# A change to a kernel

A Trainium2 kernel in raw Bass. Each change is traced through the code before it is run; then its result is given, and at the end why.

## The inputs

The reference program's inputs, by name, type and shape:

~~~text
x: float32 [16, 128, 128]
ctx_1024: float32 [16, 128, 128]
L0_xattn_Wq: float32 [16, 128, 64]
L0_xattn_Wk: float32 [16, 128, 64]
L0_xattn_Wv: float32 [16, 128, 64]
L0_xattn_Wo: float32 [1024, 128]
L0_ffn_w_gate: float32 [352, 128]
L0_ffn_w_up: float32 [352, 128]
L0_ffn_w_down: float32 [128, 352]
L1_xattn_Wq: float32 [128, 1024]
L1_xattn_Wk: float32 [128, 1024]
L1_xattn_Wv: float32 [128, 1024]
L1_xattn_Wk_ip: float32 [128, 1024]
L1_xattn_Wv_ip: float32 [128, 1024]
L1_xattn_Wo: float32 [1024, 128]
L1_xattn_bo: float32 [128]
L1_ffn_rw1: float32 [128, 512]
L1_ffn_rb1: float32 [512]
L1_ffn_rw2: float32 [512, 8]
L1_ffn_rb2: float32 [8]
L1_ffn_w1: float32 [8, 128, 512]
L1_ffn_b1: float32 [8, 512]
L1_ffn_w2: float32 [8, 512, 128]
L1_ffn_b2: float32 [8, 128]
~~~

## The kernel

This version passes the check below. Parts that the changes do not touch are left out, as marked.

~~~python
from contextlib import ExitStack
import concourse.bass as bass
from concourse import mybir
ALU = mybir.AluOpType
ACT = mybir.ActivationFunctionType
AX_X = mybir.AxisListType.X
F32 = mybir.dt.float32
F32R = mybir.dt.float32r
I32 = mybir.dt.int32
U32 = mybir.dt.uint32
P = 128
B, S, D = 16, 128, 128
H, HD = 16, 64
INNER = H * HD
PAIR = 2
GROUPS = B // PAIR
HB = 4
BLOCKS = H // HB
STEPS = BLOCKS * 2
# ... lines 20 to 24 left out
E, HID, TOPK = 8, 512, 2
KT_HID = HID // P
QUAD = 4
QUADS = B // QUAD
# ... lines 29 to 32 left out
FFN_REST = (2 * PAIR * FF + 2 * 3 * PAIR * FF // QB + 4 * PAIR * D + 4 * FF + len(FT) * D
            + PAIR * FF + PAIR * len(FT) * S + 2 * 8) - E * KT_HID * D
L1_W = {"Wq": 0, "Wk": 1024, "Wv": 2048, "Wk_ip": 3072, "Wv_ip": 4096}
L1_COLS = 5 * 1024
MOE_COLS = HID + E * HID
def build_program(nc, x, ctx_in, L0_Wq, L0_Wk, L0_Wv, L0_Wo, w_gate, w_up, w_down,
                  L1_Wq, L1_Wk, L1_Wv, L1_Wk_ip, L1_Wv_ip, L1_Wo, L1_bo,
                  rw1, rb1, rw2, rb2, w1, b1, w2, b2, out):
    keep = ExitStack()
    def sem(name):
        return keep.enter_context(nc.semaphore(name))
    def sbuf(name, shape, dt=F32, mem=None):
        return (mem or keep).enter_context(nc.sbuf_tensor(name, shape, dt))
    def psum_banks(names, mem):
        return [mem.enter_context(nc.psum_tensor(n, [P, 512], F32)) for n in names]
    with keep:
        x_sb = sbuf("x_sb", [P, B, D])
        ctxT_hi = sbuf("ctxT_hi", [P, GROUPS, S, PAIR], F32R)
        ctxT_lo = sbuf("ctxT_lo", [P, GROUPS, S, PAIR], F32R)
        xnT_hi = sbuf("xnT_hi", [P, B, S], F32R)
        xnT_lo = sbuf("xnT_lo", [P, B, S], F32R)
        ident = sbuf("ident", [P, P])
        minus_half = sbuf("minus_half", [P, B])
# ... lines 56 to 59 left out
        fsq = sbuf("fsq", [P, PAIR, D])
        fz = sbuf("fz", [P, PAIR, D])
        ones_row = sbuf("ones_row", [1, P])
        iota_e = sbuf("iota_e", [P, E])
        mem = ExitStack()
        Wo = [sbuf("Wo0", [P, INNER // P, D], F32, mem), None]
        l0_hi = sbuf("l0_hi", [P, 3, INNER], F32R, mem)
        l0_lo = sbuf("l0_lo", [P, 3, INNER], F32R, mem)
        causal = sbuf("causal", [P, S], F32, mem)
        mem.close()
        moe_hi = sbuf("moe_hi", [P, MOE_COLS], F32R)
        moe_lo = sbuf("moe_lo", [P, MOE_COLS], F32R)
# ... lines 72 to 79 stand in the diff
        rb2_bc = sbuf("rb2_bc", [P, E])
        b2_sb = sbuf("b2_sb", [E, D])
        mem = ExitStack()
        NQ = PAIR * FF
        q_xn = sbuf("q_xn", [P, NQ], F32, mem)
        q_c = sbuf("q_c", [P, NQ], F32, mem)
        q_scale = [sbuf(f"q_scale{i}", [P, 3, NQ // QB], F32, mem) for i in range(2)]
        fx = sbuf("fx", [P, PAIR, D], F32, mem)
        fy = sbuf("fy", [P, PAIR, D], F32, mem)
# ... lines 89 to 92 left out
        dnT = sbuf("dnT", [P, len(FT), D], F32, mem)
        over = ExitStack()
        fw_raw = sbuf("fw_raw", [P, 2, len(FT), P], F32, over)
        dw_raw = sbuf("dw_raw", [P, FF], F32, over)
        over.close()
        silu_h = sbuf("silu_h", [P, PAIR, FF], F32, mem)
        hqT = sbuf("hqT", [P, PAIR, len(FT), S], F32, mem)
# ... lines 100 to 105 stand in the diff
        stats = sbuf("stats", [P, B, 6], F32, mem)
        mean_var = sbuf("mean_var", [P, B, 2], F32, mem)
        w_raw = [sbuf(f"w_raw{i}", [P, INNER], F32, mem) for i in range(3)]
        ctx_sb = sbuf("ctx_sb", [P, B, D], F32, mem)
        xn_sb = [sbuf(f"xn_sb{i}", [P, QUAD, D], F32, mem) for i in range(2)]
        mem.close()
        mem = ExitStack()
# ... lines 113 to 116 left out
        probs = [sbuf(f"probs{i}", [P, HB, S], F32, mem) for i in range(2)]
        probsT = [sbuf(f"probsT{i}", [P, HB, S], F32, mem) for i in range(4)]
        headsT = sbuf("headsT", [P, PAIR, TILES, S], F32, mem)
        st_hi = [sbuf(f"st_hi{i}", [P, PAIR, S], F32R, mem) for i in range(2)]
        st_lo = [sbuf(f"st_lo{i}", [P, PAIR, S], F32R, mem) for i in range(2)]
        neg_max = sbuf("neg_max", [P, 4, 2, HB], F32, mem)
        sums = sbuf("sums", [P, 4, 2, HB], F32, mem)
# ... lines 124 to 130 stand in the diff
        idx_f = sbuf("idx_f", [P, B, TOPK], F32, mem)
# ... lines 132 to 139 stand in the diff
        mem.close()
        mem = ExitStack()
        ps_scores = psum_banks(["ps_s0", "ps_s1"], mem)
        ps_proj = psum_banks(["ps_j0", "ps_j1"], mem)
        ps_pT, ps_heads = psum_banks(["ps_t", "ps_h"], mem)
        pf = psum_banks(["pf0", "pf1"], mem)
        mem.close()
        mem = ExitStack()
# ... lines 148 to 153 stand in the diff
        s_w0 = [sem(f"w0_loaded{i}") for i in range(3)]
        s_big1 = sem("l1_raw_loaded")
        s_small = sem("small_loaded")
        s_const = sem("constants")
        s_split0_hi = sem("l0_hi_ready")
        s_split0_lo = sem("l0_lo_ready")
        s_ctxp = sem("ctx_transposed")
        s_ctx_hi = sem("ctx_hi_ready")
        s_ctx_lo = sem("ctx_lo_ready")
        s_split1 = sem("l1_split")
        s_fz = sem("ffn_pad_zeroed")
        s_fw = sem("ffn_w_loaded")
        s_bigm = sem("moe_raw_loaded")
        s_w2 = sem("w2_loaded")
        s_splitm = sem("moe_split")
        s_out = sem("out_stored")
        class Chain:
            def __init__(self, eng, name):
                self.eng, self.sem, self.n = eng, sem(name), 0
            def rebase(self, n):
                self.n = n
            def mark(self, ins):
                ins.then_inc(self.sem, 1)
                self.n = self.n + 1
            def need(self):
                self.eng.wait_ge(self.sem, self.n)
            def link(self, ins):
                ins.then_inc(self.sem, 1)
                self.n = self.n + 1
                self.eng.wait_ge(self.sem, self.n)
        def wait_pos(eng, s, n):
            if not isinstance(n, int) or n > 0:
                eng.wait_ge(s, n)
        def norm_sems(l):
            return {k: sem(f"norm{l}_{k}") for k in ("stats", "rstd", "xn", "xnT", "hi", "lo")}
        NS = {0: norm_sems(0)}
        norm_chain = [sem("norm0_chain")]
        def norm_stats(dve, l):
            chain_sem = norm_chain[l]
            for b in range(B):
                ins = nc.vector.bn_stats(stats[:, b, :], x_sb[:, b, :])
            ins.then_inc(chain_sem, 1)
            dve.wait_ge(chain_sem, 1)
            for b in range(B):
# ... lines 198 to 200 left out
            nc.vector.tensor_scalar(rstd[:, :], mean_var[:, :, 1], EPS, None, ALU.add).then_inc(NS[l]["stats"], 1)
        def norm_low(dve, l):
            with dve.Fori(0, QUADS // 2) as r:
                for j in range(2):
                    q = 2 * r + j
                    dve.wait_ge(NS[l]["hi"], q + 1)
                    nc.vector.tensor_tensor(xnT_lo[:, bass.ds(q * QUAD, QUAD), :],
                                            pn[j][:, :].rearrange("p (b s) -> p b s", b=QUAD),
                                            xnT_hi[:, bass.ds(q * QUAD, QUAD), :].bitcast(F32),
                                            ALU.subtract).then_inc(NS[l]["lo"], 1)
        def norm_gpsimd(pool, l):
# ... lines 212 to 214 left out
            nc.gpsimd.tensor_tensor(shift[:, :], mean_var[:, :, 0], rstd[:, :], ALU.mult).then_inc(NS[l]["rstd"], 1)
            pool.wait_ge(NS[l]["rstd"], 2)
            nc.gpsimd.tensor_scalar(shift[:, :], shift[:, :], -1.0, None, ALU.mult).then_inc(NS[l]["rstd"], 1)
        def norm_scalar(act, l):
            act.wait_ge(NS[l]["rstd"], 3)
            with act.Fori(0, QUADS // 2) as r:
                for j in range(2):
                    q = 2 * r + j
                    for b in range(QUAD):
                        ins = nc.scalar.activation(xn_sb[j][:, b, :], x_sb[:, bass.ds(q * QUAD + b, 1), :],
                                                   ACT.Identity, bias=shift[:, bass.ds(q * QUAD + b, 1)],
                                                   scale=rstd[:, bass.ds(q * QUAD + b, 1)])
                    ins.then_inc(NS[l]["xn"], 1)
                for j in range(2):
                    q = 2 * r + j
                    act.wait_ge(NS[l]["xnT"], q + 1)
                    nc.scalar.activation(xnT_hi[:, bass.ds(q * QUAD, QUAD), :],
                                         pn[j][:, :].rearrange("p (b s) -> p b s", b=QUAD),
                                         ACT.Copy).then_inc(NS[l]["hi"], 1)
        def norm_tensor(pe, l):
            def quad(q, j):
                pe.wait_ge(NS[l]["xn"], q + 1)
                wait_pos(pe, NS[l]["lo"], q - 1)
                for b in range(QUAD):
                    ins = nc.tensor.transpose(pn[j][:, b * S:(b + 1) * S], xn_sb[j][:, b, :], ident[:, :])
                ins.then_inc(NS[l]["xnT"], 1)
            for j in range(2):
                quad(j, j)
            with pe.Fori(1, QUADS // 2) as r:
                for j in range(2):
                    quad(2 * r + j, j)
        SS = {k: sem(k) for k in
              ("scores_ready", "masked", "shifted", "exp_ready", "sums_ready", "probs_ready", "pT_ready",
               "pT_copied", "heads_ready", "heads_copied", "out_ready", "x_updated", "q_ready", "k_ready",
               "v_ready", "q_copied", "k_copied", "v_copied", "ctx_staged", "max_ready", "sum_ready",
# ... lines 250 to 252 left out
        NG = 2 * GROUPS
# ... lines 254 to 287 left out
        def three_pass(pe, psum, w, w_cols, act_hi, act_lo, start=True, stop=True):
            hi, lo = w
            nc.tensor.matmul(psum, lo[:, w_cols], act_hi, start=start, stop=False)
            nc.tensor.matmul(psum, hi[:, w_cols], act_lo, start=False, stop=False)
            return nc.tensor.matmul(psum, hi[:, w_cols], act_hi, start=False, stop=stop)
        def trunk_tensor(pe):
            def project_q(m, g, hb, lay):
                wait_pos(pe, SS["k_copied"], m)
                bank = ps_proj[(3 * hb + 1) % 2]
# ... lines 297 to 301 left out
            def project_k(m, g, hb, lay):
                wait_pos(pe, SS["v_copied"], m - 1)
                bank = ps_proj[(3 * hb) % 2]
# ... lines 305 to 310 left out
            def project_v(m, G, hb, lay, last):
# ... lines 312 to 314 left out
                bank = ps_proj[(3 * hb) % 2]
# ... lines 316 to 324 left out
                ins.then_inc(SS["v_ready"], 1)
# ... lines 326 to 394 left out
            def step(G, g, s, lay, prev, first=False, last=False, nxt=None, f=None):
# ... lines 396 to 452 left out
                if s % 2 == 1 and (s >= 5 or not first) and s < STEPS + 4:
# ... lines 454 to 467 left out
                    ins.then_inc(SS["out_ready"], 1)
# ... lines 469 to 472 left out
        def trunk_scalar(act):
# ... lines 474 to 478 left out
            def copy_k(m, hb):
                act.wait_ge(SS["k_ready"], m + 1)
                nc.scalar.activation(KT[hb % 2][:, :, :, :],
                                     ps_proj[(3 * hb) % 2][:, :].rearrange("p (t s b) -> p t b s", t=TILES, b=PAIR),
                                     ACT.Copy).then_inc(SS["k_copied"], 1)
            def weights_slot(s):
                if s in (3, 5):
                    i = s // 2 - 1
                    act.wait_ge(SS["wT_ready"], i + 1)
                    nc.scalar.activation(guT_hi[:, i, :], pf[i][:, 0:FF], ACT.Copy).then_inc(SS["w_hi"], 1)
# ... lines 489 to 500 left out
            def high(g, bank, name):
                act.wait_ge(SS["t" + name], g + 1)
                nc.scalar.activation(xnT_hi[:, bass.ds(g * PAIR, PAIR), :],
                                     bank[:, 0:PAIR * S].rearrange("p (b s) -> p b s", b=PAIR),
                                     ACT.Copy).then_inc(SS["hi" + name], 1)
# ... lines 506 to 514 left out
            def slot(s, n, a, c, d):
                if s == 0 and a is not None:
                    act.wait_ge(SS["tA"], a + 1)
                    wait_pos(act, SS["up"], a)
                    nc.scalar.activation(fqT_hi[:, :, :].rearrange("p b s -> p (b s)"), pf[0][:, 0:PAIR * S],
                                         ACT.Copy).then_inc(SS["hiA"], 1)
                if s == 2 and c is not None:
                    for b in range(PAIR):
# ... lines 523 to 527 left out
                        nc.scalar.activation(hqT[0:FT[2][1], b, 2, :], pf[b][0:FT[2][1], 2 * S:3 * S],
                                             ACT.Copy).then_inc(SS["hT_copied"], 1)
# ... lines 530 to 537 left out
            def step(G, g, s, lay, prev, first=False, last=False, nxt=None, f=None):
# ... lines 539 to 545 left out
                if s < STEPS:
                    if par == 0 and (hb + 1 < BLOCKS or not last):
                        copy_k(m + 1, (hb + 1) % BLOCKS)
                    if par == 1:
                        act.wait_ge(SS["v_ready"], m + 1)
                        wait_pos(act, SS["heads_ready"], m - 1)
                        nc.scalar.activation(V[hb % 2][:, :, :].rearrange("p b d -> p (b d)"),
                                             ps_proj[(3 * hb) % 2][:, :], ACT.Copy).then_inc(SS["v_copied"], 1)
# ... lines 554 to 559 left out
                if (s >= 2 or not first) and s - 2 < STEPS:
                    act.wait_ge(SS["pT_ready"], n - 1)
                    wait_pos(act, SS["heads_ready"], G * BLOCKS + (s - 6) // 2 + 1)
                    nc.scalar.activation(probsT[(s - 2) % 4][:, :, :].rearrange("p h s -> p (h s)"),
                                         ps_pT[:, :], ACT.Copy).then_inc(SS["pT_copied"], 1)
                if s % 2 == 0 and (s >= 4 or not first) and s < STEPS + 4:
                    mr = G * BLOCKS + (s - 4) // 2
                    act.wait_ge(SS["heads_ready"], mr + 1)
                    wait_pos(act, SS["out_ready"], mr)
                    nc.scalar.activation(headsT[:, :, :, :].rearrange("p b t s -> p (b t s)"),
                                         ps_heads[:, :], ACT.Copy).then_inc(SS["heads_copied"], 1)
# ... lines 571 to 576 left out
        def trunk_vector(dve):
            chain, count = Chain(dve, "t_chain"), {}
            def update_x(mr, g):
                dve.wait_ge(SS["out_ready"], mr + 1)
                wait_pos(dve, SS["x_updated"], mr)
                xs = x_sb[:, bass.ds(g * PAIR, PAIR), :]
                nc.vector.tensor_tensor(xs, ps_heads[:, 0:PAIR * D].rearrange("p (b d) -> p b d", b=PAIR), xs,
                                        ALU.add).then_inc(SS["x_updated"], 1)
# ... lines 585 to 622 left out
            def weights_slot(s, part):
# ... lines 624 to 647 left out
                if (s, part) in ((4, 2), (6, 2)):
                    i = s // 2 - 2
                    dve.wait_ge(SS["w_hi"], i + 1)
                    nc.vector.tensor_tensor(guT_lo[:, i, :], pf[i][:, 0:FF], guT_hi[:, i, :].bitcast(F32),
                                            ALU.subtract).then_inc(SS["w_lo"], 1)
            def row_sums(which, xs):
                chain.mark(nc.vector.tensor_reduce(fmean[:, which, :], xs, AX_X, ALU.add))
            def center(which, dst, xs, name):
                chain.need()
                nc.vector.scalar_tensor_tensor(out=dst[:, :, :], in0=bc_d(fmean[:, which, :]), scalar=-1.0 / D,
                                               in1=xs, op0=ALU.mult, op1=ALU.add).then_inc(SS["center" + name], 1)
# ... lines 659 to 661 left out
            def low(g, bank, name):
                dve.wait_ge(SS["hi" + name], g + 1)
                nc.vector.tensor_tensor(xnT_lo[:, bass.ds(g * PAIR, PAIR), :],
                                        bank[:, 0:PAIR * S].rearrange("p (b s) -> p b s", b=PAIR),
                                        xnT_hi[:, bass.ds(g * PAIR, PAIR), :].bitcast(F32),
                                        ALU.subtract).then_inc(SS["lo" + name], 1)
# ... lines 668 to 673 left out
            def slot(s, part, n, a, c, d):
# ... lines 675 to 712 left out
                if a is not None and at == (0, 3):
                    dve.wait_ge(SS["hiA"], a + 1)
                    nc.vector.tensor_tensor(fqT_lo[:, :, :],
                                            pf[0][:, 0:PAIR * S].rearrange("p (b s) -> p b s", b=PAIR),
                                            fqT_hi[:, :, :].bitcast(F32), ALU.subtract).then_inc(SS["loA"], 1)
                if c is not None:
                    if at == (3, 2):
                        dve.wait_ge(SS["down"], c + 1)
                        nc.vector.tensor_tensor(x_of(c), pf[1][:, 0:PAIR * D].rearrange("p (b d) -> p b d", b=PAIR),
                                                x_of(c), ALU.add).then_inc(SS["x_ffn"], 1)
# ... lines 723 to 731 left out
                if d is not None:
                    if at == (4, 3):
                        dve.wait_ge(SS["x_updated"], (GROUPS + d + 1) * BLOCKS)
# ... lines 735 to 738 left out
                    if at == (6, 3):
                        scale_rows(d, 2, fz, "D").then_inc(SS["xnD"], 1)
# ... lines 741 to 764 left out
            def step(G, g, s, lay, prev, first=False, last=False, nxt=None, f=None):
# ... lines 766 to 783 left out
                if s < STEPS:
# ... lines 785 to 788 left out
                    if lay == 0:
                        nc.vector.tensor_tensor(sc[:, :, :], src,
                                                causal[:, :].rearrange("p (a s) -> p a s", a=1).broadcast_to([P, HB, S]),
                                                ALU.add).then_inc(SS["masked"], 1)
# ... lines 793 to 806 left out
                if s < STEPS:
                    dve.wait_ge(SS["max_ready"], n + 1)
                    for i, (k0, k1) in enumerate(SEGS[lay]):
                        ins = nc.vector.tensor_tensor(sc[:, :, k0:k1], src[:, :, k0:k1],
                                                      over_keys(neg_max[:, s % 4, i, :], k1 - k0), ALU.add)
                    ins.then_inc(SS["shifted"], 1)
                if (s >= 1 or not first) and s - 1 < STEPS:
                    dve.wait_ge(SS["sum_ready"], n)
                    nc.vector.reciprocal(rsums[:, p4, 0:len(SEGS[before]), :],
# ... lines 816 to 822 left out
        def trunk_gpsimd(pool):
            def stage(G, g, lay):
                for i, (k0, k1) in enumerate(SEGS[lay]):
                    for st, src in ((st_hi, ctxT_hi), (st_lo, ctxT_lo)):
                        ins = nc.gpsimd.tensor_copy(st[i][:, :, k0:k1],
                                                    src[:, bass.ds(g, 1), k0:k1, :].rearrange("p g s b -> p (g b) s"))
                ins.then_inc(SS["ctx_staged"], 1)
            def rstd_of(g, which, name):
                pool.wait_ge(SS["ms" + name], g + 1)
                nc.gpsimd.tensor_tensor(frstd[:, which, :], fms[:, which, :], eps_sb[:, :],
                                        ALU.add).then_inc(SS["rstd" + name], 1)
# ... lines 834 to 836 left out
            def slot(s, n, a, c, d):
# ... lines 838 to 841 left out
                if s == 6 and d is not None:
                    rstd_of(d, 2, "D")
            def step(G, g, s, lay, prev, first=False, last=False, nxt=None, f=None):
# ... lines 845 to 847 left out
                if (s >= 1 or not first) and s - 1 < STEPS:
# ... lines 849 to 851 left out
                    for i, (k0, k1) in enumerate(SEGS[prev if s == 0 else lay]):
                        ins = nc.gpsimd.tensor_tensor(probs[(s - 1) % 2][:, :, k0:k1], scores[r][:, :, k0:k1],
                                                      rsums[:, r, i, :].rearrange("p (h a) -> p h a", a=1)
                                                      .broadcast_to([P, HB, k1 - k0]), ALU.mult)
                    ins.then_inc(SS["probs_ready"], 1)
                if lay == 0:
                    hi, lo, loaded, n_loads, split, per = l1_hi, l1_lo, s_big1, 5, s_split1, L1_COLS // GROUPS
                else:
                    hi, lo, loaded, n_loads, split, per = moe_hi, moe_lo, s_bigm, 2, s_splitm, MOE_COLS // GROUPS
                s_copy, s_low = ((1, 3), (5, 6))[lay]
                if s == s_copy:
                    if isinstance(g, int) and g == 0:
                        pool.wait_ge(loaded, 16 * n_loads)
                        if lay == 1:
                            pool.wait_ge(SS["x_updated"], GROUPS * BLOCKS)
                    cols = bass.ds(g * per, per)
                    nc.gpsimd.tensor_copy(hi[:, cols], big_raw[:, cols]).then_inc(split, 1)
                if s == s_low:
                    cols = bass.ds(g * per, per)
                    pool.wait_ge(split, 2 * g + 1)
                    nc.gpsimd.tensor_tensor(lo[:, cols], big_raw[:, cols], hi[:, cols].bitcast(F32),
                                            ALU.subtract).then_inc(split, 1)
                if s == STEPS - 1 and not last:
                    pool.wait_ge(SS["v_ready"], (G + 1) * BLOCKS)
                    if nxt != lay:
                        for st in (st_hi, st_lo):
                            nc.gpsimd.memset(st[0][:, :, TEXT:S].bitcast(F32), 0.0)
                            nc.gpsimd.memset(st[1][:, :, 0:TEXT].bitcast(F32), 0.0)
                    stage(G + 1, 0 if nxt != lay else g + 1, nxt)
            stage(0, 0, 0)
# ... lines 882 to 889 stand in the diff
        def moe_tensor(pe, slot):
            pe.wait_ge(s_splitm, 2 * GROUPS)
            nb = E * KT_HID + KT_HID
            nc.tensor.transpose(pm_b[:, 0:nb], bias_rows[:, :], ident[0:nb, 0:nb]).then_inc(MS["bias"], 1)
            def router_tile(q, k):
                wait_pos(pe, MS["r_silu"], q * KT_HID + k - 1)
                three_pass(pe, pm_h[k % 2][:, :], (moe_hi, moe_lo), slice(k * P, (k + 1) * P),
                           xnT_hi[:, bass.ds(q * QUAD, QUAD), :],
                           xnT_lo[:, bass.ds(q * QUAD, QUAD), :]).then_inc(MS["rh"], 1)
            def router_logits(q, k):
                pe.wait_ge(MS["r_silu"], q * KT_HID + k + 1)
                if k == 0:
                    wait_pos(pe, MS["lg_copied"], q)
                for b in range(QUAD):
                    ins = nc.tensor.matmul(pm_l[:, b * E:(b + 1) * E], hidT[k][:, b, :], rw2_sb[:, k, :],
                                           start=(k == 0 and b == 0), stop=(k == KT_HID - 1), skip_group_check=True)
                ins.then_inc(MS["lg"], 1)
            for k in range(KT_HID):
                router_tile(0, k)
            slot(7, None, None, None, GROUPS - 1)
            pe.wait_ge(SS["x_updated"], NG * BLOCKS)
            for k in range(KT_HID):
                router_tile(1, k)
                router_logits(0, k)
            pe.wait_ge(SS["loD"], GROUPS)
            with pe.Fori(2, QUADS) as q:
                for k in range(KT_HID):
                    router_tile(q, k)
# ... lines 918 to 957 stand in the diff
            act.wait_ge(MS["bias"], 1)
            nc.scalar.activation(biasT[:, :], pm_b[:, 0:nb], ACT.Copy).then_inc(MS["bias_copied"], 1)
            act.wait_ge(MS["bias_copied"], 1)
            def router(q):
                for k in range(KT_HID):
                    act.wait_ge(MS["rh"], q * KT_HID + k + 1)
                    wait_pos(act, MS["lg"], (q - 1) * KT_HID + k + 1)
                    nc.scalar.activation(hidT[k][:, :, :].rearrange("p b s -> p (b s)"), pm_h[k % 2][:, :], ACT.Silu,
                                         bias=biasT[:, E * KT_HID + k:E * KT_HID + k + 1]).then_inc(MS["r_silu"], 1)
            router(0)
            slot(7, None, None, None, GROUPS - 1)
            with act.Fori(1, QUADS) as q:
                router(q)
            act.wait_ge(MS["lg"], QUADS * KT_HID)
            def experts(q, first=False):
                for e in range(E):
# ... lines 974 to 995 stand in the diff
                nc.vector.tensor_tensor(lq, pm_l[:, 0:QUAD * E].rearrange("p (b e) -> p b e", b=QUAD),
                                        rb2_bc[:, :].rearrange("p (a e) -> p a e", a=1).broadcast_to([P, QUAD, E]),
                                        ALU.add).then_inc(MS["lg_copied"], 1)
            dve.wait_ge(MS["lg_copied"], QUADS)
            for b in range(B):
                ins = nc.vector.max(top_val[:, b, :], logits[:, b, :])
            ins.then_inc(MS["top"], 1)
# ... lines 1003 to 1052 stand in the diff
            for q in range(QUADS):
                for b in range(QUAD):
                    ins = nc.tensor.transpose(pn[2 + q][:, b * S:(b + 1) * S], ctx_sb[:, q * QUAD + b, :], ident[:, :])
                ins.then_inc(s_ctxp, 1)
        def ctx_view(t, q):
            return t[:, q * 2:q * 2 + 2, :, :].rearrange("p g s b -> p g b s")
        def ctx_psum(q):
            return pn[2 + q][:, :].rearrange("p (g b s) -> p g b s", g=QUAD // PAIR, b=PAIR)
        def setup_scalar(act):
            for i in range(3):
                act.wait_ge(s_w0[i], 16)
                nc.scalar.activation(l0_hi[:, i, :], w_raw[i][:, :], ACT.Copy).then_inc(s_split0_hi, 1)
            for q in range(QUADS):
                act.wait_ge(s_ctxp, q + 1)
                nc.scalar.activation(ctx_view(ctxT_hi, q), ctx_psum(q), ACT.Copy).then_inc(s_ctx_hi, 1)
        def setup_vector(dve):
            for i in range(3):
                dve.wait_ge(s_split0_hi, i + 1)
                nc.vector.tensor_tensor(l0_lo[:, i, :], w_raw[i][:, :], l0_hi[:, i, :].bitcast(F32),
                                        ALU.subtract).then_inc(s_split0_lo, 1)
            for q in range(QUADS):
                dve.wait_ge(s_ctx_hi, q + 1)
# ... lines 1075 to 1080 stand in the diff
            sp.dma_start(ctx_sb[:, :, :], ctx_in.rearrange("b s d -> s b d")).then_inc(s_ctx, 16)
            for i, w in enumerate((L0_Wq, L0_Wk, L0_Wv)):
                sp.dma_start(w_raw[i][:, :].rearrange("d (h e) -> d h e", h=H),
                             w.rearrange("h d e -> d h e")).then_inc(s_w0[i], 16)
            sp.dma_start(Wo[0][:, :, :], L0_Wo.rearrange("(t p) n -> p t n", p=P)).then_inc(s_small, 16)
            sp.wait_ge(s_fz, 1)
            for i, w in enumerate((w_gate, w_up)):
                sp.dma_start(fw_raw[:, i, 0:2, :], w[0:2 * P, :].rearrange("(t p) n -> p t n", p=P)).then_inc(s_fw, 16)
                sp.dma_start(fw_raw[0:FT[2][1], i, 2, :], w[2 * P:FF, :]).then_inc(s_fw, 16)
            sp.dma_start(dw_raw[:, :], w_down).then_inc(s_fw, 16)
            for name, w in (("Wq", L1_Wq), ("Wk", L1_Wk), ("Wv", L1_Wv), ("Wk_ip", L1_Wk_ip), ("Wv_ip", L1_Wv_ip)):
                sp.dma_start(big_raw[:, L1_W[name]:L1_W[name] + INNER], w).then_inc(s_big1, 16)
            sp.dma_start(Wo[1][:, :, :], L1_Wo.rearrange("(t p) n -> p t n", p=P)).then_inc(s_small, 16)
            sp.dma_start(bias_rows[0:E * KT_HID, :], b1.rearrange("e (k p) -> (e k) p", p=P)).then_inc(s_small, 16)
            sp.dma_start(bias_rows[E * KT_HID:, :], rb1.rearrange("(k p) -> k p", p=P)).then_inc(s_small, 16)
            for bb in range(PAIR):
                sp.dma_start(bo2[:, bb, :], L1_bo.rearrange("(a n) -> a n", a=1)).then_inc(s_small, 16)
            sp.dma_start(rw2_sb[:, :, :], rw2.rearrange("(k p) e -> p k e", p=P)).then_inc(s_small, 16)
            sp.dma_start(rb2_bc[:, :], rb2.rearrange("(a e) -> a e", a=1).broadcast_to([P, E])).then_inc(s_small, 16)
            sp.dma_start(b2_sb[:, :], b2).then_inc(s_small, 16)
            sp.wait_ge(s_split1, 2 * GROUPS)
            sp.dma_start(big_raw[:, 0:HID], rw1).then_inc(s_bigm, 16)
            sp.dma_start(big_raw[:, HID:MOE_COLS].rearrange("d (e n) -> d e n", e=E),
# ... lines 1104 to 1114 stand in the diff
            nc.gpsimd.memset(ident[:, :], 0.0).then_inc(s_const, 1)
            nc.gpsimd.memset(fw_raw[:, :, 2, :], 0.0).then_inc(s_fz, 1)
            nc.gpsimd.memset(causal[:, :], 0.0)
            nc.gpsimd.memset(minus_half[:, :], -0.5)
            nc.gpsimd.memset(eps_sb[:, :], EPS)
            nc.gpsimd.memset(ones_row[:, :], 1.0)
            pool.wait_ge(s_const, 1)
            nc.gpsimd.affine_select(out=ident[:, :], in_=ident[:, :], compare_op=ALU.not_equal, fill=1.0,
                                    base=0, pattern=[[-1, P]], channel_multiplier=1).then_inc(s_const, 1)
            pool.wait_ge(s_const, 2)
            nc.gpsimd.iota(iota_e[:, :], pattern=[[1, E]], base=0, channel_multiplier=0,
# ... lines 1126 to 1129 left out
            pool.wait_ge(s_ctx_lo, QUADS)
            pool.wait_ge(NS[0]["lo"], QUADS)
            trunk_gpsimd(pool)
        @block.scalar
        def _(act):
# ... lines 1135 to 1137 left out
            act.wait_ge(NS[0]["lo"], QUADS)
            moe_scalar(act, trunk_scalar(act))
        @block.tensor
        def _(pe):
            setup_tensor(pe)
            norm_tensor(pe, 0)
            pe.wait_ge(NS[0]["lo"], QUADS)
            pe.wait_ge(s_ctx_lo, QUADS)
# ... lines 1146 to 1149 left out
        def _(dve):
# ... lines 1151 to 1155 left out
            dve.wait_ge(NS[0]["lo"], QUADS)
# ... lines 1157 to 1163 left out
_OUT = (B, S, D)
def kernel(**inputs):
# ... lines 1166 to 1171 left out
    for name in _INS:
        a = _np.ascontiguousarray(inputs[name])
        arrays[f"in_{name}_dram"] = a
        args.append(nc.dram_tensor(f"in_{name}_dram", a.shape, _mybir.dt.from_np(a.dtype), kind="ExternalInput").ap())
    args.append(nc.dram_tensor("out_dram", _OUT, _mybir.dt.float32, kind="ExternalOutput").ap())
# ... lines 1177 to 1179 left out
~~~

## The check

Each version is built for the chip and then run in the instruction-level simulator with its race detector on. The run must end, and the outputs must be finite and agree with the reference within bounds. A version can fail by a data race, a semaphore race, a deadlock, NaN or inf, wrong values, a read of memory that it has not written, or a refusal by the build. The simulator fills memory that was never written with NaN and refuses most reads of bytes that still belong to an earlier tile.

## Change 1, to the kernel above

~~~diff
--- before.py
+++ after.py
@@ -72,8 +72,13 @@
         Wo[1] = sbuf("Wo1", [P, INNER // P, D])
         bo2 = sbuf("bo2", [1, PAIR, D])
         big_raw = sbuf("big_raw", [P, L1_COLS])
-        l1_hi = sbuf("l1_hi", [P, L1_COLS], F32R)
-        l1_lo = sbuf("l1_lo", [P, L1_COLS], F32R)
+        mem = ExitStack()
+        l1_hi = sbuf("l1_hi", [P, L1_COLS], F32R, mem)
+        l1_lo = sbuf("l1_lo", [P, L1_COLS], F32R, mem)
+        mem.close()
+        w2_hi = sbuf("w2_hi", [P, E, KT_HID, D], F32R)
+        w2_lo = sbuf("w2_lo", [P, E, KT_HID, D], F32R)
+        hidT = [sbuf(f"hidT{i}", [P, QUAD, S]) for i in range(KT_HID)]
         bias_rows = sbuf("bias_rows", [E * KT_HID + KT_HID, P])
         biasT = sbuf("biasT", [P, E * KT_HID + KT_HID])
         rw2_sb = sbuf("rw2_sb", [P, KT_HID, E])
@@ -100,6 +105,8 @@
         mem.close()
         w2_sb = sbuf("w2_sb", [P, E, KT_HID, D], F32)
         ffn_rest = sbuf("ffn_rest", [P, FFN_REST])
+        gatesT = big_raw[0:E, 0:B * S].rearrange("e (b s) -> e b s", b=B)
+        gates_dram = nc.dram_tensor("gates_scratch", (E, B, S), F32, kind="Internal").ap()
         mem = ExitStack()
         shift = sbuf("shift", [P, B], F32, mem)
         rstd = sbuf("rstd", [P, B], F32, mem)
@@ -124,7 +131,12 @@
         rsums = sbuf("rsums", [P, 4, 2, HB], F32, mem)
         mem.close()
         mem = ExitStack()
-        hidT = [sbuf(f"hidT{i}", [P, QUAD, S], F32, mem) for i in range(KT_HID)]
+        hid_hi = [sbuf(f"hid_hi{i}", [P, QUAD, S], F32R, mem) for i in range(KT_HID)]
+        hid_lo = [sbuf(f"hid_lo{i}", [P, QUAD, S], F32R, mem) for i in range(KT_HID)]
+        gate_bc = sbuf("gate_bc", [P, E, QUAD, S], F32, mem)
+        gated = big_raw[:, B * S:B * S + QUAD * S]
+        gatesT_q = big_raw[0:E, B * S + QUAD * S:B * S + 2 * QUAD * S]
+        accT = sbuf("accT", [P, QUAD, S], F32, mem)
         logits = sbuf("logits", [P, B, E], F32, mem)
         top_val = sbuf("top_val", [P, B, E], F32, mem)
         top_idx = sbuf("top_idx", [P, B, E], U32, mem)
@@ -132,8 +144,6 @@
         gate_p = sbuf("gate_p", [P, 4, B], F32, mem)
         pick = sbuf("pick", [P, TOPK, B, E], F32, mem)
         gates = sbuf("gates", [P, B, E], F32, mem)
-        gstat = sbuf("gstat", [P, QUAD, E], F32, mem)
-        gatesT = sbuf("gatesT", [E, QUAD, S], F32, mem)
         mem.close()
         mem = ExitStack()
         pn = psum_banks([f"pn{i}" for i in range(8)], mem)
@@ -148,6 +158,7 @@
         pm_h = psum_banks(["pm_h0", "pm_h1"], mem)
         pm_y = psum_banks(["pm_y0", "pm_y1"], mem)
         pm_b, pm_l = psum_banks(["pm_b", "pm_l"], mem)
+        pm_y += psum_banks(["pm_y2", "pm_y3"], mem)
         mem.close()
         s_x = sem("x_loaded")
         s_ctx = sem("ctx_loaded")
@@ -882,8 +893,9 @@
             trunk(pool, step)
             slot(6, None, None, None, GROUPS - 1)
         MS = {k: sem(f"m_{k}") for k in
-              ("rh", "r_silu", "lg", "lg_copied", "top", "exp", "gates", "gT", "gT_copied", "b2y", "x_b2",
-               "eh", "e_silu", "y", "y_added", "bias", "bias_copied", "dif", "gstat")}
+              ("rh", "r_silu", "lg", "lg_copied", "top", "exp", "gates", "gT", "gT_copied", "gT_quad", "gT_stored", "bc_loaded",
+               "w2_hi", "w2_lo", "eh", "e_silu", "e_hi", "e_lo", "y", "y_gated", "y_summed", "out_ready", "x_final",
+               "bias", "bias_copied", "dif")}
         RH = slice(0, HID)
         def expert_cols(e, k):
             return slice(HID + e * HID + k * P, HID + e * HID + (k + 1) * P)
@@ -918,40 +930,53 @@
                     router_logits(q - 1, k)
             for k in range(KT_HID):
                 router_logits(QUADS - 1, k)
-            pe.wait_ge(s_w2, 16)
-            def experts(q):
-                xh, xl = xnT_hi[:, bass.ds(q * QUAD, QUAD), :], xnT_lo[:, bass.ds(q * QUAD, QUAD), :]
-                def second(e, k):
-                    pe.wait_ge(MS["e_silu"], (q * E + e) * KT_HID + k + 1)
-                    if k == 0:
-                        wait_pos(pe, MS["y_added"], q * E + e - 1)
-                    for b in range(QUAD):
-                        ins = nc.tensor.matmul(pm_y[e % 2][:, b * D:(b + 1) * D], hidT[k][:, b, :],
-                                               w2_sb[:, e, k, :], start=(k == 0 and b == 0),
-                                               stop=(k == KT_HID - 1), skip_group_check=True)
-                    ins.then_inc(MS["y"], 1)
-                for i in range(E * KT_HID + 1):
-                    if i < E * KT_HID:
-                        e, k = i // KT_HID, i % KT_HID
-                        wait_pos(pe, MS["e_silu"], (q * E + e) * KT_HID + k - 1)
-                        three_pass(pe, pm_h[k % 2][:, :], (moe_hi, moe_lo), expert_cols(e, k),
-                                   xh, xl).then_inc(MS["eh"], 1)
-                    if i > 0:
-                        second((i - 1) // KT_HID, (i - 1) % KT_HID)
-                pe.wait_ge(MS["gstat"], q + 1)
+            pe.wait_ge(MS["w2_lo"], 1)
+            def first(q, e, k):
+                wait_pos(pe, MS["e_silu"], (q * E + e) * KT_HID + k - 1)
+                three_pass(pe, pm_h[k % 2][:, :], (moe_hi, moe_lo), expert_cols(e, k),
+                           xnT_hi[:, bass.ds(q * QUAD, QUAD), :],
+                           xnT_lo[:, bass.ds(q * QUAD, QUAD), :]).then_inc(MS["eh"], 1)
+            def second(q, e, k):
+                pe.wait_ge(MS["e_lo"], (q * E + e) * KT_HID + k + 1)
+                if k == 0:
+                    wait_pos(pe, MS["y_gated"], q * E + e - 3)
+                hh, hl = (t[k][:, :, :].rearrange("p b s -> p (b s)") for t in (hid_hi, hid_lo))
+                bank = pm_y[e % 4][:, :]
+                nc.tensor.matmul(bank, w2_lo[:, e, k, :], hh, start=(k == 0), stop=False)
+                nc.tensor.matmul(bank, w2_hi[:, e, k, :], hl, start=False, stop=False)
+                nc.tensor.matmul(bank, w2_hi[:, e, k, :], hh, start=False,
+                                 stop=(k == KT_HID - 1)).then_inc(MS["y"], 1)
+            def finish(q):
+                pe.wait_ge(MS["y_summed"], (q + 1) * (E - 1))
+                pe.wait_ge(MS["gT_quad"], q + 1)
+                wait_pos(pe, MS["x_final"], q)
+                for b in range(QUAD):
+                    nc.tensor.matmul(pm_l[:, b * D:(b + 1) * D], accT[:, b, :], ident[:, :], start=True, stop=False)
+                    ins = nc.tensor.matmul(pm_l[:, b * D:(b + 1) * D], gatesT_q[:, b * S:(b + 1) * S], b2_sb[:, :],
+                                           start=False, stop=True)
+                ins.then_inc(MS["out_ready"], 1)
+            def gates_transpose(q):
+                pe.wait_ge(MS["gates"], 1)
                 wait_pos(pe, MS["gT_copied"], q)
                 for b in range(QUAD):
-                    ins = nc.tensor.transpose(pm_b[0:E, b * S:(b + 1) * S], gstat[:, b, :], ident[:, :])
+                    ins = nc.tensor.transpose(pm_b[0:E, b * S:(b + 1) * S], gates[:, q * QUAD + b, :], ident[:, :])
                 ins.then_inc(MS["gT"], 1)
-                wait_pos(pe, MS["x_b2"], q)
-                pe.wait_ge(MS["gT_copied"], q + 1)
-                for b in range(QUAD):
-                    ins = nc.tensor.matmul(pm_l[:, b * D:(b + 1) * D], gatesT[:, b, :], b2_sb[:, :],
-                                           start=True, stop=True)
-                ins.then_inc(MS["b2y"], 1)
-            experts(0)
+            TILES_E = E * KT_HID
+            LAG = 2
+            def experts(q, is_first=False):
+                for i in range(TILES_E + LAG):
+                    if i < TILES_E:
+                        first(q, i // KT_HID, i % KT_HID)
+                    if i >= LAG:
+                        second(q, (i - LAG) // KT_HID, (i - LAG) % KT_HID)
+                    if is_first and i in (8, 10, 12, 14):
+                        gates_transpose((i - 8) // 2)
+                    if not is_first and i == LAG:
+                        finish(q - 1)
+            experts(0, True)
             with pe.Fori(1, QUADS) as q:
                 experts(q)
+            finish(QUADS - 1)
         def moe_scalar(act, slot):
             nc.scalar.preload_act_table(ACT.Silu)
             nb = E * KT_HID + KT_HID
@@ -974,22 +999,27 @@
                     for k in range(KT_HID):
                         i = (q * E + e) * KT_HID + k
                         act.wait_ge(MS["eh"], i + 1)
-                        wait_pos(act, MS["y"], i - KT_HID + 1)
+                        wait_pos(act, MS["e_lo"], i - KT_HID + 1)
                         nc.scalar.activation(hidT[k][:, :, :].rearrange("p b s -> p (b s)"), pm_h[k % 2][:, :],
                                              ACT.Silu, bias=biasT[:, e * KT_HID + k:e * KT_HID + k + 1])\
                             .then_inc(MS["e_silu"], 1)
+                        act.wait_ge(MS["e_silu"], i + 1)
+                        wait_pos(act, MS["y"], i - KT_HID + 1)
+                        nc.scalar.activation(hid_hi[k][:, :, :], hidT[k][:, :, :], ACT.Copy).then_inc(MS["e_hi"], 1)
                     if first and e == 0:
                         act.wait_ge(MS["dif"], 1)
                         nc.scalar.activation(gate_p[:, 1, :], gate_p[:, 0, :], ACT.Exp).then_inc(MS["exp"], 1)
                         nc.scalar.preload_act_table(ACT.Silu)
-                act.wait_ge(MS["gT"], q + 1)
-                wait_pos(act, MS["b2y"], q)
-                nc.scalar.activation(gatesT[:, :, :].rearrange("e b s -> e (b s)"), pm_b[0:E, :],
-                                     ACT.Copy).then_inc(MS["gT_copied"], 1)
             experts(0, True)
             with act.Fori(1, QUADS) as q:
                 experts(q)
         def moe_vector(dve):
+            dve.wait_ge(s_w2, 16)
+            dve.wait_ge(SS["v_ready"], NG * BLOCKS)
+            nc.vector.tensor_copy(w2_hi[:, :, :, :], w2_sb[:, :, :, :]).then_inc(MS["w2_hi"], 1)
+            dve.wait_ge(MS["w2_hi"], 1)
+            nc.vector.tensor_tensor(w2_lo[:, :, :, :], w2_sb[:, :, :, :], w2_hi[:, :, :, :].bitcast(F32),
+                                    ALU.subtract).then_inc(MS["w2_lo"], 1)
             with dve.Fori(0, QUADS) as q:
                 dve.wait_ge(MS["lg"], (q + 1) * KT_HID)
                 lq = logits[:, bass.ds(q * QUAD, QUAD), :]
@@ -1003,50 +1033,91 @@
             dve.wait_ge(MS["top"], 1)
             nc.vector.tensor_tensor(gate_p[:, 0, :], top_val[:, :, 1], top_val[:, :, 0],
                                     ALU.subtract).then_inc(MS["dif"], 1)
-            for b in range(B):
-                ins = nc.vector.max_index(top_idx[:, b, :], top_val[:, b, :], logits[:, b, :])
-            ins.then_inc(MS["top"], 1)
-            dve.wait_ge(MS["top"], 2)
-            nc.vector.tensor_copy(idx_f[:, :, :], top_idx[:, :, 0:TOPK]).then_inc(MS["top"], 1)
-            dve.wait_ge(MS["exp"], 1)
             chain = Chain(dve, "m_chain")
-            chain.link(nc.vector.tensor_scalar(gate_p[:, 0, :], gate_p[:, 1, :], 1.0, None, ALU.add))
-            chain.link(nc.vector.reciprocal(gate_p[:, 2, :], gate_p[:, 0, :]))
-            chain.link(nc.vector.tensor_tensor(gate_p[:, 3, :], gate_p[:, 1, :], gate_p[:, 2, :], ALU.mult))
-            dve.wait_ge(MS["top"], 3)
-            def over_e(v):
-                return v.rearrange("p (b a) -> p b a", a=1).broadcast_to([P, B, E])
-            for c in range(TOPK):
-                chain.link(nc.vector.tensor_tensor(
-                    pick[:, c, :, :], over_e(idx_f[:, :, c]),
-                    iota_e[:, :].rearrange("p (a e) -> p a e", a=1).broadcast_to([P, B, E]), ALU.is_equal))
-                chain.link(nc.vector.tensor_tensor(pick[:, c, :, :], pick[:, c, :, :], over_e(gate_p[:, 2 + c, :]),
-                                                   ALU.mult))
-            nc.vector.tensor_tensor(gates[:, :, :], pick[:, 0, :, :], pick[:, 1, :, :],
-                                    ALU.add).then_inc(MS["gates"], 1)
-            dve.wait_ge(MS["gates"], 1)
-            def experts(q):
-                wait_pos(dve, MS["gT"], q)
-                wait_pos(dve, MS["y_added"], q * E)
-                nc.vector.tensor_copy(gstat[:, :, :], gates[:, bass.ds(q * QUAD, QUAD), :]).then_inc(MS["gstat"], 1)
-                dve.wait_ge(MS["gstat"], q + 1)
-                for e in range(E):
-                    dve.wait_ge(MS["y"], (q * E + e + 1) * KT_HID)
-                    wait_pos(dve, MS["y_added"], q * E + e)
-                    for b in range(QUAD):
-                        xb = x_sb[:, bass.ds(q * QUAD + b, 1), :].rearrange("p a d -> p (a d)")
-                        ins = nc.vector.scalar_tensor_tensor(out=xb, in0=pm_y[e % 2][:, b * D:(b + 1) * D],
-                                                             scalar=gstat[:, b, e:e + 1], in1=xb,
-                                                             op0=ALU.mult, op1=ALU.add)
-                    ins.then_inc(MS["y_added"], 1)
-                dve.wait_ge(MS["b2y"], q + 1)
-                dve.wait_ge(MS["y_added"], (q + 1) * E)
+            def gate_indices():
+                for b in range(B):
+                    ins = nc.vector.max_index(top_idx[:, b, :], top_val[:, b, :], logits[:, b, :])
+                ins.then_inc(MS["top"], 1)
+                dve.wait_ge(MS["top"], 2)
+                nc.vector.tensor_copy(idx_f[:, :, :], top_idx[:, :, 0:TOPK]).then_inc(MS["top"], 1)
+            def gate_values():
+                dve.wait_ge(MS["exp"], 1)
+                chain.link(nc.vector.tensor_scalar(gate_p[:, 0, :], gate_p[:, 1, :], 1.0, None, ALU.add))
+                chain.link(nc.vector.reciprocal(gate_p[:, 2, :], gate_p[:, 0, :]))
+                chain.link(nc.vector.tensor_tensor(gate_p[:, 3, :], gate_p[:, 1, :], gate_p[:, 2, :], ALU.mult))
+                dve.wait_ge(MS["top"], 3)
+                def over_e(v):
+                    return v.rearrange("p (b a) -> p b a", a=1).broadcast_to([P, B, E])
+                for c in range(TOPK):
+                    chain.link(nc.vector.tensor_tensor(
+                        pick[:, c, :, :], over_e(idx_f[:, :, c]),
+                        iota_e[:, :].rearrange("p (a e) -> p a e", a=1).broadcast_to([P, B, E]), ALU.is_equal))
+                    chain.link(nc.vector.tensor_tensor(pick[:, c, :, :], pick[:, c, :, :], over_e(gate_p[:, 2 + c, :]),
+                                                       ALU.mult))
+                nc.vector.tensor_tensor(gates[:, :, :], pick[:, 0, :, :], pick[:, 1, :, :],
+                                        ALU.add).then_inc(MS["gates"], 1)
+            def gates_copy(q):
+                dve.wait_ge(MS["gT"], q + 1)
+                nc.vector.tensor_copy(gatesT[:, q * QUAD:(q + 1) * QUAD, :].rearrange("e b s -> e (b s)"),
+                                      pm_b[0:E, :]).then_inc(MS["gT_copied"], 1)
+            def low(q, e, k):
+                i = (q * E + e) * KT_HID + k
+                dve.wait_ge(MS["e_hi"], i + 1)
+                wait_pos(dve, MS["y"], i - KT_HID + 1)
+                nc.vector.tensor_tensor(hid_lo[k][:, :, :], hidT[k][:, :, :], hid_hi[k][:, :, :].bitcast(F32),
+                                        ALU.subtract).then_inc(MS["e_lo"], 1)
+            def gate_sum(q, e):
+                n = q * E + e
+                dve.wait_ge(MS["y"], (n + 1) * KT_HID)
+                dve.wait_ge(MS["bc_loaded"], (n + 1) * 16)
+                if e > 1:
+                    wait_pos(dve, MS["y_summed"], q * (E - 1) + e - 1)
+                elif e == 1:
+                    wait_pos(dve, MS["y_summed"], q * (E - 1))
+                    dve.wait_ge(MS["y_gated"], n)
+                acc = accT[:, :, :].rearrange("p b s -> p (b s)")
+                g = gate_bc[:, e, :, :].rearrange("p b s -> p (b s)")
+                if e == 0:
+                    wait_pos(dve, MS["out_ready"], q)
+                    ins = nc.vector.tensor_tensor(acc, pm_y[e % 4][:, :], g, ALU.mult)
+                    ins.then_inc(MS["y_gated"], 1)
+                else:
+                    nc.vector.tensor_tensor(gated[:, :], pm_y[e % 4][:, :], g, ALU.mult).then_inc(MS["y_gated"], 1)
+                    dve.wait_ge(MS["y_gated"], n + 1)
+                    nc.vector.tensor_tensor(acc, acc, gated[:, :], ALU.add).then_inc(MS["y_summed"], 1)
+            def quad_gates(q):
+                wait_pos(dve, MS["out_ready"], q)
+                nc.vector.tensor_copy(gatesT_q, gatesT[:, bass.ds(q * QUAD, QUAD), :]
+                                      .rearrange("e b s -> e (b s)")).then_inc(MS["gT_quad"], 1)
+            def finish(q):
+                dve.wait_ge(MS["out_ready"], q + 1)
                 xq = x_sb[:, bass.ds(q * QUAD, QUAD), :]
                 nc.vector.tensor_tensor(xq, pm_l[:, :].rearrange("p (b d) -> p b d", b=QUAD), xq,
-                                        ALU.add).then_inc(MS["x_b2"], 1)
-            experts(0)
+                                        ALU.add).then_inc(MS["x_final"], 1)
+            GATE_LAG = 3
+            FIRST = {0: 15, 1: 16, 2: 17, 3: 19}
+            def experts(q, first=False):
+                if not first:
+                    quad_gates(q - 1)
+                for i in range(E * KT_HID + GATE_LAG):
+                    if i < E * KT_HID:
+                        low(q, i // KT_HID, i % KT_HID)
+                    if first and i == 1:
+                        gate_indices()
+                    if first and i == 5:
+                        gate_values()
+                    if first and i in (10, 12, 14, 16):
+                        gates_copy((i - 10) // 2)
+                    if not first and i == GATE_LAG + 1:
+                        finish(q - 1)
+                    for e in range(E):
+                        if i == (FIRST[e] if first and e in FIRST else (e + 1) * KT_HID - 1 + GATE_LAG):
+                            gate_sum(q, e)
+            experts(0, True)
             with dve.Fori(1, QUADS) as q:
                 experts(q)
+            quad_gates(QUADS - 1)
+            finish(QUADS - 1)
         def setup_tensor(pe):
             pe.wait_ge(s_const, 2)
             pe.wait_ge(s_ctx, 16)
@@ -1075,6 +1146,14 @@
                 nc.vector.tensor_tensor(ctx_view(ctxT_lo, q), ctx_psum(q), ctx_view(ctxT_hi, q).bitcast(F32),
                                         ALU.subtract).then_inc(s_ctx_lo, 1)
         block = keep.enter_context(nc.Block())
+        def load_gates(sp, q, e):
+            sp.dma_start(gate_bc[:, e:e + 1, :, :],
+                         gates_dram[e:e + 1, bass.ds(q * QUAD, QUAD), :].rearrange("(a e) b s -> a e b s", a=1)
+                         .broadcast_to([P, 1, QUAD, S])).then_inc(MS["bc_loaded"], 16)
+        def store(sp, q):
+            sp.wait_ge(MS["x_final"], q + 1)
+            sp.dma_start(out.rearrange("b s d -> s b d")[:, bass.ds(q * QUAD, QUAD), :],
+                         x_sb[:, bass.ds(q * QUAD, QUAD), :]).then_inc(s_out, 16)
         @block.sync
         def _(sp):
             sp.dma_start(x_sb[:, :, :], x.rearrange("b s d -> s b d")).then_inc(s_x, 16)
@@ -1104,11 +1183,21 @@
                          w1.rearrange("e d n -> d e n")).then_inc(s_bigm, 16)
             sp.wait_ge(SS["loC"], GROUPS)
             sp.dma_start(w2_sb[:, :, :, :], w2.rearrange("e (k p) n -> p e k n", p=P)).then_inc(s_w2, 16)
-            out_v = out.rearrange("b s d -> s b d")
             for q in range(QUADS):
-                sp.wait_ge(MS["x_b2"], q + 1)
-                sp.dma_start(out_v[:, q * QUAD:(q + 1) * QUAD, :],
-                             x_sb[:, q * QUAD:(q + 1) * QUAD, :]).then_inc(s_out, 16)
+                quad = slice(q * QUAD, (q + 1) * QUAD)
+                sp.wait_ge(MS["gT_copied"], q + 1)
+                sp.dma_start(gates_dram[:, quad, :], gatesT[:, quad, :]).then_inc(MS["gT_stored"], 16)
+                if q == 0:
+                    sp.wait_ge(MS["gT_stored"], 16)
+                    for e in range(E):
+                        load_gates(sp, 0, e)
+            sp.wait_ge(MS["gT_stored"], 16 * QUADS)
+            with sp.Fori(1, QUADS) as q:
+                for e in range(E):
+                    sp.wait_ge(MS["y_gated"], (q - 1) * E + e + 1)
+                    load_gates(sp, q, e)
+                store(sp, q - 1)
+            store(sp, QUADS - 1)
             sp.wait_ge(s_out, 16 * QUADS)
         @block.gpsimd
         def _(pool):
~~~

### Trace

1. Hunks in order.
 - Lines 72-: `l1_hi`/`l1_lo` become an overlay; `w2_hi`, `w2_lo` and `hidT` lie over it.
 - 100-: `gatesT` becomes a view of `big_raw`; a DRAM tensor `gates_scratch` is added.
 - 124-: `hid_hi`, `hid_lo`, `gate_bc`, `accT` are added; `gated`, `gatesT_q` are views of `big_raw`; `gstat` goes.
 - 148-: `pm_y` grows to four banks.
 - 882-: new semaphores, among them `gT_stored`, `bc_loaded`, `y_gated`, `y_summed`.
 - 918-: TensorE experts with LAG 2, `finish`, `gates_transpose`.
 - 974-: ScalarE adds the `hid_hi` copy.
 - 1003-: VectorE does `w2` split, `low`, `gate_sum`, `finish`.
 - 1075- and 1104-: sync adds `load_gates`, `store` and a loop.

2. Overlay over `l1`. Two buffers of 5120*4 bytes make 40960 bytes. `w2_hi` and `w2_lo` take 16384 each and `hidT` takes 4*2048: 40960 exactly. `hidT` lies on the tail of `l1_lo`. Does the router write it while TensorE still reads L1 weights? ScalarE waits `MS["rh"]`, incremented by a matmul after the trunk; matmuls complete in program order, so the weight reads are over. The `w2_hi` copy waits `SS["v_ready"], NG * BLOCKS` after the whole VectorE trunk, which has consumed the last scores and so the last q and k. It closes.

3. Total SBUF. The MoE overlay's new buffers are 8+8+16+2 KiB, with old `hidT` (8 KiB) gone from it. It shares its base with trunk buffers whose declarations are partly left out, so the total cannot be formed.

4. PSUM. `pm_h` 2, `pm_y` 2, `pm_b`, `pm_l`, two more: eight banks. The last two lie on `pf0`, `pf1`; `pe.wait_ge(SS["loD"], GROUPS)` follows their last readers. `second` waits `y_gated >= qE+e-3`, so tile n-4 of the same bank has been read. In `finish`, each `b` opens and closes its group before the next start clears bits, so nothing is lost.

5. ScalarE and `hid` buffers. For tile i, `hidT[k]` is rewritten after `e_lo >= i-3`, so tile i-4 was read by `low`. `hid_hi` and `hid_lo` are rewritten after `y >= i-3`, so the matmuls of tile i-4 are done. `e_silu >= i+1` precedes the copy. F32R operands are written by instructions with F32R outputs. Closed.

6. Does the first quad deadlock? `gates_transpose(0)` on TensorE comes at i=8 and needs `gates`, made on VectorE at i=5. That needs `exp`, issued by ScalarE after tile 3; `low(5)` needs only `y >= 2`, from TensorE i=3. `gates_transpose(3)` at i=14 needs `gT_copied >= 3`, from VectorE i=14; `low(14)` there needs `first(14)`, issued before the transpose. VectorE i=15 runs `gate_sum(0,0)`; its load needs only `gT_copied >= 1`, from i=10. TensorE i=18 starts e=4 and needs `y_gated >= 1`, from VectorE i=15. `second(28)` needs `y_gated >= 4`, from i=19. No cycle.

7. Middle trip q=1. VectorE starts with `quad_gates(0)`, then `low`. TensorE at i=2 waits `y_summed >= 7` and `gT_quad >= 1`; both are behind VectorE already. VectorE `finish(0)` at i=4 waits `out_ready >= 1`, from TensorE i=2. `gate_sum(1,0)` at i=6 needs `bc_loaded >= 144`; sync issues that load after `y_gated >= 1`. The store waits `x_final >= 1` after all eight loads of the trip, which need at most `y_gated >= 8`. The last trip, q=3, has the same offsets, then `finish(3)` and `store(3)`. No hang.

8. `accT` and `gated`. e=0 writes `acc` after `out_ready >= q`; e=1 waits `y_gated >= n`, so that write is seen. For e>1, `y_summed >= q*7+e-1` covers both the reuse of `gated` and the accumulator. Closed. `gatesT_q` is rewritten only after `out_ready >= q`.

9. `gatesT` is written by VectorE and later read by VectorE in `quad_gates` with no direct wait on `gT_copied`. Is it ordered? For quad 0, sync waits `gT_copied >= 1`, stores, loads, and VectorE waits `bc_loaded`. For quads 1 to 3, sync waits `gT_stored >= 64` before the loads of q=1, whose completions VectorE awaits before those reads. Provided `bc_loaded` is sound, this closes; that semaphore comes next.

10. `gT_stored`: the first store is alone in flight at `sp.wait_ge(MS["gT_stored"], 16)`; the others are awaited as 64, the full total. Sound. `s_out` and `s_w2` are likewise awaited only in full.

11. `bc_loaded`. At q=0 sync runs `for e in range(E): load_gates(sp, 0, e)` with no wait between trips, and every trip ends in `.then_inc(MS["bc_loaded"], 16)`. Eight DMAs, possible total 128, are in flight on one semaphore. VectorE waits `dve.wait_ge(MS["bc_loaded"], (n + 1) * 16)`: 16 for e=0, 32 for e=1, and so on, intermediate values of the shared count.

12. Does queue order rescue this? The Trainium skill's DMA page says completion is not FIFO per issuing engine, and that with two DMAs sharing one semaphore the wait for the earlier one's count can pass on increments of the later. Here value 16 may be made of nine increments of load 0 and seven of load 1, with some partitions of `gate_bc[:, 0]` still unlanded. Is there another order on VectorE before `gate_sum(0,0)`? Its other wait is `MS["y"]`, a TensorE count with no path from the loads. None.

13. Does the loop mend it? In trip q=1, `load_gates(1, 0)` waits only `y_gated >= 1`, while loads (0,1) to (0,7) may be unfinished. So its increments can meet the waits 32 to 128 too. A VectorE read of `gate_bc[:, e]` is then also unordered with its DMA write. The passing code gives `w_raw` one semaphore per load (`s_w0[i]`), and awaits `s_big1` only as `16 * n_loads`; the new semaphore departs from both forms.

14. Reuse of `gate_bc`: each new load waits the `y_gated` count of its reader, so the write-after-read side is sound. `gates_dram` is read only after its stores were awaited.

15. Weighing. Buffers, banks and waits among engines close, and no cycle exists. The remaining fault is step 11: a wait on a partial count that different DMAs can meet, present at the first `gate_sum` on every schedule. The unordered read of `gate_bc` is its consequence, so a semaphore race is ranked above a data race. The forecast is a failure by semaphore race on `bc_loaded`.

Verdict before the run: it fails with a semaphore race (chance of passing: 12 in 100).

### Result

The version failed with a semaphore race.

~~~text
SemaphoreRace: DVE (I-9169) waits for semaphore $194 m_bc_loaded >= 16, which can be met by SP (I-85) (incremented it to 16) and also by SP (I-92) (incremented it to 128): on hardware the wait may pass after either.
~~~

## Trying a fix

Steps 11 to 13 found it: I-85 and I-92 are likely the first and eighth loads of quad 0, bringing `m_bc_loaded` ($194) to 16 and 128, and DVE I-9169 is the wait for 16. A repair can give each slice `gate_bc[:, e]` its own count.

~~~diff
--- before.py
+++ after.py
@@ -894,7 +894,8 @@
             slot(6, None, None, None, GROUPS - 1)
         MS = {k: sem(f"m_{k}") for k in
-              ("rh", "r_silu", "lg", "lg_copied", "top", "exp", "gates", "gT", "gT_copied", "gT_quad", "gT_stored", "bc_loaded",
+              ("rh", "r_silu", "lg", "lg_copied", "top", "exp", "gates", "gT", "gT_copied", "gT_quad", "gT_stored",
                "w2_hi", "w2_lo", "eh", "e_silu", "e_hi", "e_lo", "y", "y_gated", "y_summed", "out_ready", "x_final",
                "bias", "bias_copied", "dif")}
+        bc_loaded = [sem(f"m_bc_loaded{e}") for e in range(E)]
         RH = slice(0, HID)
         def expert_cols(e, k):
@@ -1070,5 +1071,5 @@
                 n = q * E + e
                 dve.wait_ge(MS["y"], (n + 1) * KT_HID)
-                dve.wait_ge(MS["bc_loaded"], (n + 1) * 16)
+                dve.wait_ge(bc_loaded[e], (q + 1) * 16)
                 if e > 1:
                     wait_pos(dve, MS["y_summed"], q * (E - 1) + e - 1)
@@ -1150,5 +1151,5 @@
             sp.dma_start(gate_bc[:, e:e + 1, :, :],
                          gates_dram[e:e + 1, bass.ds(q * QUAD, QUAD), :].rearrange("(a e) b s -> a e b s", a=1)
-                         .broadcast_to([P, 1, QUAD, S])).then_inc(MS["bc_loaded"], 16)
+                         .broadcast_to([P, 1, QUAD, S])).then_inc(bc_loaded[e], 16)
         def store(sp, q):
             sp.wait_ge(MS["x_final"], q + 1)
~~~

Each semaphore now has one load in flight. Load (q, e) is issued after `y_gated` passes (q-1)*E+e, so after VectorE's wait for 16*q on the same semaphore, and its 16 increments belong to the wait for 16*(q+1). Seven more semaphores are needed; $194 leaves likely room below 256. The remaining risk is a fault that the first message hid, in the left-out overlays or in numerical agreement. Chance of passing: 84 in 100.

The patched version passed the check.

The run confirms that one semaphore per expert removes the race and that no second fault shows in this check; the seven added semaphores fit the build. The patched version was not run on a chip. The patch cures the fault and gives up nothing: the eight loads of the first quad still go out with no wait between them. The reading of I-85 and I-92 as the first and eighth loads stays likely. No other printed line waits for or increments `m_bc_loaded`.

## Why change 1 failed

The deciding rule: a wait for at least a count races with an increment that it did not count, when that increment is ordered neither after the wait nor after the increments counted. The Trainium skill's DMA page gives the cause on the chip: completion is not FIFO per issuing engine. Before the change no DMA fed the gates; VectorE copied them into `gstat` and waited for its own copy.

A chip could be harmed too: by that page `gate_sum` can multiply by `gate_bc` rows not yet landed (not run).

The trace in hindsight. The forecast was right, by the true cause; steps 11 and 12 decided it. Step 13's extension to later quads agrees with the code, but the message shows only the wait for 16. Two steps have slips that do not touch the verdict. Step 1 lists the `w2` split under hunk 1003 and the removal of `gstat` under 124, but the diff prints them in hunks 974 and 132. Step 6 says that `low(5)` needs only `y >= 2`; it also waits for `e_hi >= 6`, which comes by way of ScalarE from `first(5)` at TensorE i=5, before the transpose at i=8, so no cycle arises.

Step 9 hung the order of the `gatesT` reads on `bc_loaded`; the patched version supplies it through `bc_loaded[e]`. Step 3 left the SBUF total open because declarations are left out; that the build reached the simulator settles it. Steps 6 and 7 found no deadlock; the patched version, with the same loops, ran to its end.

To carry over. When a change queues several DMAs on one semaphore and the consumer waits for a partial count, check that every increment which the wait does not count is ordered after the wait or after the increments that it counts; otherwise give each buffer its own semaphore or await the full total.
